# Three-layer per-batch adapter network with threshold-selected quantisation

A Trainium2 kernel in raw Bass, and a series of changes to it. Each change is traced through the code, then its result is given.

The kernel runs eight batches through a pipeline of three stages: step `s` does layer 0 and its quantisation for batch `s`, layer 2 for batch `s - 1` and the low-rank layer 3 for batch `s - 2`. SP loads inputs and weights and stores results, PE does the matmuls, and ACT writes rounded hi parts whose remainders DVE or Pool subtract into lo parts. Quantisation spreads over ACT, Pool and DVE through three rotating `cand` and `mask` buffers. In step `B` the last layer 2 reuses `w0_hi`, `w0_lo`, `x_hi` and `x_lo` for a full hi/lo split of the weights and of `x2`. Counting semaphores order every handover between engines, and Pool also waits on its own counts between some of its instructions.

## The inputs

The reference program's inputs, by name, type and shape:

~~~text
x: float32 [8, 256, 1024]
itok_B_0_2: int32 [8]
condB_thresholds: float32 [8]
condB_deltas: float32 [8]
condB_zeropoints: float32 [8]
itok_B_3_7: int32 [8]
L0_cond_W: float32 [1024, 1024]
L0_cond_lora_A: float32 [5, 1024, 32]
L0_cond_lora_B_w: float32 [1024, 32]
L2_cond_weight: float32 [8, 1024, 1024]
L3_cond_A: float32 [8, 1024, 16]
L3_cond_B: float32 [8, 16, 1024]
~~~

## The kernel

This version passes the check below.

~~~python
from contextlib import ExitStack
import concourse.bass as bass
import numpy as np
from concourse import mybir
ALU = mybir.AluOpType
ACT = mybir.ActivationFunctionType
F32 = mybir.dt.float32
F32R = mybir.dt.float32r
BF16 = mybir.dt.bfloat16
I16 = mybir.dt.int16
I32 = mybir.dt.int32
P = 128
B, S, D = 8, 256, 1024
T = D // P
BW = T * S
UW = BW // 2
CW = BW // 4
QUAD = 32
R0 = 32
R3 = 16
G = 8
TOP_LEVEL = 63.0
ROUND = 12582912.0
CANDS = 3
MASKS = 3
K_SPLIT = 2
K_WHOLE = T - K_SPLIT
STEEP = 2.0 ** 40
BELOW_ONE = 1.0 - 2.0 ** -24
POOL_GROUPS = (1, 2, 3, 4, 5, 6, 7)
def build(nc, x, labels, adapters, thresholds, deltas, zeropoints, w0, a0, b0, w2, b3, a3, out):
    with ExitStack() as ctx:
        def sb(name, shape, dt):
            return ctx.enter_context(nc.sbuf_tensor(name, shape, dt))
        def ps(name, shape):
            return ctx.enter_context(nc.psum_tensor(name, shape, F32))
        def sem(name):
            return ctx.enter_context(nc.semaphore(name))
        w0_hi = sb("w0_hi", [P, T, T * P], F32R)
        w0_lo = sb("w0_lo", [P, T, T * P], F32R)
        w2_sb = sb("w2_sb", [P, T, T * P], F32)
        w2_hi = sb("w2_hi", [P, 2, 2, K_SPLIT * P], F32R)
        w2_lo = sb("w2_lo", [P, 2, 2, K_SPLIT * P], F32R)
        x2_hi = sb("x2_hi", [P, K_SPLIT * S], F32R)
        x2_lo = sb("x2_lo", [P, K_SPLIT * S], F32R)
        x_raw = sb("x_raw", [P, BW], F32)
        x_hi = sb("x_hi", [P, 2, BW], F32R)
        x_lo = sb("x_lo", [P, 2, BW], F32R)
        a0_raw = sb("a0_raw", [P, T, R0], F32)
        a0_split = sb("a0_split", [P, T, 4, R0], F32R)
        b0_split = sb("b0_split", [P, D], F32R)
        low_split = sb("low_split", [P, S], F32R)
        magnitude = sb("magnitude", [P, UW], F32)
        cand = sb("cand", [P, CANDS, UW], F32)
        mask = sb("mask", [P, MASKS, UW], BF16)
        x2 = sb("x2", [P, 2, BW], F32)
        x3 = sb("x3", [P, BW], F32)
        result = sb("result", [P, 2, CW], F32)
        b3_raw = sb("b3_raw", [P, T, R3], F32)
        b3_wide = sb("b3_wide", [P, T, 4, QUAD], F32)
        a3_raw = sb("a3_raw", [P, D], F32)
        a3_split = sb("a3_split", [P, D], F32R)
        bx_split = sb("bx_split", [P, S], F32R)
        ident = sb("ident", [P, P], F32)
        zero = sb("zero", [P, 1], F32)
        table_warmup = sb("table_warmup", [P, 1], F32)
        thr = sb("thr", [P, G], F32)
        delta = sb("delta", [P, G], F32)
        zp = sb("zp", [P, G], F32)
        sorted_thr = sb("sorted_thr", [P, G], F32)
        thr_bias = sb("thr_bias", [P, G], F32)
        inv_delta = sb("inv_delta", [P, G], F32)
        top = sb("top", [P, G], F32)
        lower = sb("lower", [P, G], F32)
        upper = sb("upper", [P, G], F32)
        label_ids = sb("label_ids", [1, B], I32)
        adapter_ids = sb("adapter_ids", [1, B], I32)
        l0_ps = ps("l0_ps", [P, 2, UW])
        l2_ps = ps("l2_ps", [P, 2, CW])
        l3_ps = ps("l3_ps", [P, CW])
        bx_ps = ps("bx_ps", [P, CW])
        ids_loaded = sem("ids_loaded")
        params_loaded = sem("params_loaded")
        b0_loaded = sem("b0_loaded")
        w0_loaded = [sem(f"w0_loaded{o}") for o in range(T)]
        x_loaded = sem("x_loaded")
        a0_loaded = sem("a0_loaded")
        w2_loaded = [sem(f"w2_loaded{q}") for q in range(4)]
        b3_loaded = sem("b3_loaded")
        a3_loaded = sem("a3_loaded")
        out_stored = [sem(f"out_stored{q}") for q in range(4)]
        ident_zeroed = sem("ident_zeroed")
        ident_ready = sem("ident_ready")
        gaps_zeroed = sem("gaps_zeroed")
        param_step = sem("param_step")
        sp_waited = sem("sp_waited")
        dve_waited = sem("dve_waited")
        pool_waited = sem("pool_waited")
        diag_added = sem("diag_added")
        w0_hi_done = sem("w0_hi_done")
        w0_split_done = sem("w0_split_done")
        b0_hi_done = sem("b0_hi_done")
        b0_split_done = sem("b0_split_done")
        x_hi_done = sem("x_hi_done")
        x_split_done = sem("x_split_done")
        a0_hi_done = sem("a0_hi_done")
        a0_split_done = sem("a0_split_done")
        low_done = sem("low_done")
        low_hi_done = sem("low_hi_done")
        low_split_done = sem("low_split_done")
        l0_done = sem("l0_done")
        mag_done = sem("mag_done")
        rounded = sem("rounded")
        masked = sem("masked")
        scaled_dve = sem("scaled_dve")
        scaled_pool = sem("scaled_pool")
        clipped = sem("clipped")
        merged = sem("merged")
        zeroed = sem("zeroed")
        x2_done = sem("x2_done")
        l2_done = sem("l2_done")
        x3_done = sem("x3_done")
        x2_hi_done = sem("x2_hi_done")
        x2_split_done = sem("x2_split_done")
        w2_hi_done = sem("w2_hi_done")
        w2_split_done = sem("w2_split_done")
        last_x2_hi_done = sem("last_x2_hi_done")
        last_x2_split_done = sem("last_x2_split_done")
        last_w2_hi_done = sem("last_w2_hi_done")
        last_w2_split_pool = sem("last_w2_split_pool")
        last_w2_split_done = sem("last_w2_split_done")
        b3_done = sem("b3_done")
        a3_hi_done = sem("a3_hi_done")
        a3_split_done = sem("a3_split_done")
        bx_done = sem("bx_done")
        bx_hi_done = sem("bx_hi_done")
        bx_split_done = sem("bx_split_done")
        l3_done = sem("l3_done")
        out_done = sem("out_done")
        pool_share = len(POOL_GROUPS)
        dve_share = G - pool_share
        def all_steps(engine, step):
            step(0, 0, True, False, False)
            step(1, 1, True, True, False)
            with engine.Fori(1, B // 2 - 1) as pair:
                s = pair * 2
                step(s, 0, True, True, True)
                step(s + 1, 1, True, True, True)
            step(B - 2, 0, True, True, True)
            step(B - 1, 1, True, True, True)
            step(B, 0, False, True, True)
            step(B + 1, 1, False, False, True)
        def first(s):
            return isinstance(s, int) and s == 0
        def has_next(s):
            return not (isinstance(s, int) and s >= B - 1)
        def w2_split_at(s):
            return ((0, 6), (1, 0)) if isinstance(s, int) and s == 1 else ((1, 2), (1, 4))
        def low_rank_at(s):
            if first(s):
                return 0, 6
            return (1, 4) if isinstance(s, int) and s == 1 else (1, 6)
        def l0_unit(s, half):
            if isinstance(s, int) and s == 1 and half == 1:
                return l2_ps[:, :, :].rearrange("p n w -> p (n w)")
            return l0_ps[:, half, :]
        def l2_bank(s, q):
            if isinstance(s, int) and s == 1:
                return l0_ps[:, 1, (q % 2) * CW:(q % 2 + 1) * CW]
            return l2_ps[:, q % 2, :]
        def l3_bank(s, q):
            if isinstance(s, int) and s >= B:
                return l0_ps[:, q // 2, (q % 2) * CW:(q % 2 + 1) * CW]
            return l3_ps[:, :]
        def result_chunk(s, parity, q):
            if isinstance(s, int) and s >= B:
                return x2[:, parity, q * CW:(q + 1) * CW]
            return result[:, q % 2, :]
        block = ctx.enter_context(nc.Block())
        @block.sync
        def _(sp):
            def load_x(n):
                sp.dma_start(x_raw[:, :], x[bass.ds(n, 1)].rearrange("b p w -> p (b w)")).then_inc(x_loaded, 16)
            def load_a0(n):
                label = sp.value_load(label_ids[0:1, bass.ds(n, 1)], min_val=0, max_val=a0.shape[0] - 1)
                sp.dma_start(a0_raw[:, :, :].rearrange("p k r -> p (k r)"),
                             a0[bass.ds(label, 1)].rearrange("l p w -> p (l w)")).then_inc(a0_loaded, 16)
            for q in range(4):
                sp.sem_inc(out_stored[q], 1)
            load_x(0)
            sp.dma_start(w2_sb[:, 0, :], w0[0]).then_inc(w0_loaded[0], 16)
            sp.dma_start(label_ids[:, :], labels.rearrange("(a n) -> a n", a=1)).then_inc(ids_loaded, 16)
            sp.dma_start(adapter_ids[:, :], adapters.rearrange("(a n) -> a n", a=1)).then_inc(ids_loaded, 16)
            sp.dma_start(w2_sb[:, 1, :], w0[1]).then_inc(w0_loaded[1], 16)
            sp.wait_ge(ids_loaded, 2 * 16)
            load_a0(0)
            for q in range(4):
                sp.dma_start(a3_raw[q * QUAD:(q + 1) * QUAD, :], b0).then_inc(b0_loaded, 16)
            sp.dma_start(w2_sb[:, 2, :], w0[2]).then_inc(w0_loaded[2], 16)
            for dst, src in ((thr, thresholds), (delta, deltas), (zp, zeropoints)):
                sp.dma_start(dst[:, :], src.rearrange("(a n) -> a n", a=1).to_broadcast([P, G]))\
                  .then_inc(params_loaded, 16)
            for o in range(3, T):
                sp.dma_start(w2_sb[:, o, :], w0[o]).then_inc(w0_loaded[o], 16)
            sp.wait_ge(x_split_done, 1)
            load_x(1)
            sp.wait_ge(a0_split_done, 1)
            load_a0(1)
            def step(s, parity, stage_a, stage_b, stage_c):
                if stage_a and not first(s) and has_next(s):
                    sp.wait_ge(x_split_done, s + 1)
                    sp.sem_inc(sp_waited, 1)
                    load_x(s + 1)
                    sp.wait_ge(a0_split_done, s + 1)
                    sp.sem_inc(sp_waited, 1)
                    load_a0(s + 1)
                if stage_b:
                    adapter = sp.value_load(adapter_ids[0:1, bass.ds(s - 1, 1)], min_val=0, max_val=b3.shape[0] - 1)
                    if stage_c:
                        sp.wait_ge(b3_done, s - 1)
                        sp.sem_inc(sp_waited, 1)
                        sp.wait_ge(a3_split_done, (s - 1) * 2)
                        sp.sem_inc(sp_waited, 1)
                    else:
                        sp.wait_ge(gaps_zeroed, 2)
                    sp.dma_start(b3_raw[:, :, :].rearrange("p k r -> p (k r)"),
                                 b3[bass.ds(adapter, 1)].rearrange("l p w -> p (l w)")).then_inc(b3_loaded, 16)
                    for q in range(4):
                        sp.dma_start(a3_raw[q * QUAD:q * QUAD + R3, :],
                                     a3[bass.ds(adapter, 1)].rearrange("l r w -> r (l w)")).then_inc(a3_loaded, 16)
                if stage_a:
                    adapter = sp.value_load(adapter_ids[0:1, bass.ds(s, 1)], min_val=0, max_val=b3.shape[0] - 1)
                for q in range(4):
                    if stage_a:
                        if first(s):
                            sp.wait_ge(w0_split_done, 2 * q + 2)
                        else:
                            sp.wait_ge(l2_done, (s - 1) * 4 + (q + 1))
                            sp.sem_inc(sp_waited, 1)
                        sp.dma_start(w2_sb[:, 2 * q:2 * q + 2, :],
                                     w2[bass.ds(adapter, 1), q].rearrange("l p o w -> p (l o) w"))\
                          .then_inc(w2_loaded[q], 16)
                    if stage_c:
                        sp.wait_ge(out_done, (s - 2) * 4 + (q + 1))
                        sp.sem_inc(sp_waited, 1)
                        sp.dma_start(out[bass.ds(s - 2, 1), q].rearrange("b p w -> p (b w)"),
                                     result_chunk(s, parity, q)).then_inc(out_stored[q], 16)
            all_steps(sp, step)
            for q in range(4):
                sp.wait_ge(out_stored[q], 16 * B + 1)
        @block.gpsimd
        def _(pool):
            pool.memset(ident[:, :], 0.0).then_inc(ident_zeroed, 1)
            pool.wait_ge(ident_zeroed, 1)
            pool.affine_select(out=ident[:, :], in_=ident[:, :], compare_op=ALU.not_equal, fill=1.0,
                               base=0, pattern=[[-1, P]], channel_multiplier=1).then_inc(ident_ready, 1)
            pool.memset(zero[:, :], 0.0).then_inc(ident_ready, 1)
            pool.memset(b3_wide[:, :, :, :], 0.0).then_inc(gaps_zeroed, 1)
            pool.wait_ge(b0_split_done, 1)
            pool.memset(a3_raw[:, :], 0.0).then_inc(gaps_zeroed, 1)
            def rescale(s, half, stage_b):
                if stage_b and (half, 0) in w2_split_at(s):
                    split_w2(s, 3)
                for k in POOL_GROUPS:
                    c = cand[:, k % CANDS, :]
                    pool.wait_ge(rounded, (s * 2 + half) * G + (k + 1))
                    pool.sem_inc(pool_waited, 1)
                    pool.tensor_scalar(c, c, -ROUND, delta[:, k:k + 1], ALU.add, ALU.mult)\
                        .then_inc(scaled_pool, 1)
                    if stage_b and (half, k) in w2_split_at(s):
                        split_w2(s, 2 + w2_split_at(s).index((half, k)))
            def split_w2(s, q):
                pool.wait_ge(w2_hi_done, (s - 1) * 4 + (q + 1))
                pool.sem_inc(pool_waited, 1)
                pool.tensor_tensor(w2_lo[:, q % 2, :, :], w2_sb[:, 2 * q:2 * q + 2, K_WHOLE * P:],
                                   w2_hi[:, q % 2, :, :].bitcast(F32), ALU.subtract).then_inc(w2_split_done, 1)
            def step(s, parity, stage_a, stage_b, stage_c):
                if stage_a and stage_b:
                    split_w2(s, 0)
                    split_w2(s, 1)
                if stage_c:
                    pool.wait_ge(b3_loaded, (s - 1) * 16)
                    if not stage_b:
                        pool.wait_ge(bx_done, s - 2)
                    pool.sem_inc(pool_waited, 1)
                    pool.tensor_copy(b3_wide[:, :, :, 0:R3],
                                     b3_raw[:, :, :].unsqueeze(2).to_broadcast([P, T, 4, R3])).then_inc(b3_done, 1)
                    if not stage_a and stage_b:
                        for o in range(2):
                            pool.wait_ge(last_w2_hi_done, o + 1)
                            pool.tensor_tensor(w0_lo[:, o, :], w2_sb[:, o, :], w0_hi[:, o, :].bitcast(F32), ALU.subtract)\
                                .then_inc(last_w2_split_pool, 1)
                    pool.wait_ge(a3_hi_done, s - 1)
                    pool.wait_ge(b3_done, s - 1)
                    if not stage_a:
                        pool.wait_ge(last_w2_split_pool, 2)
                    for n, q in enumerate((1, 3)):
                        rows = slice(q * QUAD, q * QUAD + R3)
                        pool.tensor_tensor(a3_split[rows, :], a3_raw[rows, :],
                                           a3_split[rows, :].bitcast(F32), ALU.subtract)\
                            .then_inc(a3_split_done, 1)
                        pool.wait_ge(a3_split_done, (s - 2) * 2 + (n + 1))
                if stage_a:
                    rescale(s, 0, stage_b)
                    rescale(s, 1, stage_b)
            pool.wait_ge(params_loaded, 3 * 16)
            all_steps(pool, step)
        @block.scalar
        def _(act):
            def split_w0(o):
                act.wait_ge(diag_added, o + 1)
                act.activation(w0_hi[:, o, :], w2_sb[:, o, :], ACT.Copy).then_inc(w0_hi_done, 1)
            def split_batch(s, parity):
                act.wait_ge(x_loaded, (s + 1) * 16)
                act.activation(x_hi[:, parity, :], x_raw[:, :], ACT.Copy).then_inc(x_hi_done, 1)
                if first(s):
                    split_w0(0)
                act.wait_ge(a0_loaded, (s + 1) * 16)
                act.activation(a0_split[:, :, :, :], a0_raw[:, :, :].unsqueeze(2).to_broadcast([P, T, 4, R0]),
                               ACT.Copy).then_inc(a0_hi_done, 1)
            def low_rank_hi(s):
                act.wait_ge(low_done, s + 1)
                if not first(s):
                    act.wait_ge(l0_done, s * 2)
                act.activation(low_split[:, :], bx_ps[:, 0:S], ACT.Copy).then_inc(low_hi_done, 1)
            act.wait_ge(ident_ready, 2)
            act.activation(table_warmup[:, :], zero[:, :], ACT.Abs)
            split_batch(0, 0)
            for o in range(T):
                if o > 0:
                    split_w0(o)
                else:
                    act.wait_ge(b0_loaded, 4 * 16)
                    act.activation(b0_split[:, :], a3_raw[:, :], ACT.Copy, scale=0.5).then_inc(b0_hi_done, 1)
                if o == 1:
                    low_rank_hi(0)
            def split_bx(s):
                act.wait_ge(bx_done, s - 1)
                act.activation(bx_split[:, :], bx_ps[:, 0:S], ACT.Copy).then_inc(bx_hi_done, 1)
            def split_x2(s, parity):
                if not (isinstance(s, int) and s == 1):
                    act.wait_ge(l2_done, (s - 1) * 4)
                act.wait_ge(x2_done, s * 2)
                act.activation(x2_hi[:, :], x2[:, 1 - parity, K_WHOLE * S:], ACT.Copy).then_inc(x2_hi_done, 1)
            def split_w2(s, q):
                if not (isinstance(s, int) and s == 1 and q < 2):
                    act.wait_ge(l2_done, (s - 1) * 4 + (q - 1))
                act.wait_ge(w2_loaded[q], s * 16)
                act.activation(w2_hi[:, q % 2, :, :], w2_sb[:, 2 * q:2 * q + 2, K_WHOLE * P:], ACT.Copy)\
                   .then_inc(w2_hi_done, 1)
            def last_split_w2(o):
                act.wait_ge(w2_loaded[o // 2], 16 * B)
                act.activation(w0_hi[:, o, :], w2_sb[:, o, :], ACT.Copy).then_inc(last_w2_hi_done, 1)
            def quantise(s, half, parity, stage_b, stage_c):
                unit = s * 2 + half
                src = l0_unit(s, half)
                act.wait_ge(l0_done, 4 if isinstance(s, int) and s == 1 else unit + 1)
                if not (first(s) and half == 0):
                    act.wait_ge(masked, unit * G)
                act.activation(magnitude[:, :], src, ACT.Abs).then_inc(mag_done, 1)
                def candidate(k):
                    if k >= CANDS:
                        act.wait_ge(merged, unit * G + (k - CANDS + 1))
                    elif not (first(s) and half == 0):
                        act.wait_ge(merged, unit * G - (G - 1 - k) % CANDS)
                    act.activation(cand[:, k % CANDS, :], src, ACT.Identity, bias=ROUND,
                                   scale=inv_delta[:, k:k + 1]).then_inc(rounded, 1)
                def test(j):
                    if j >= MASKS:
                        act.wait_ge(merged, unit * G + (j - MASKS + 2))
                    elif not (first(s) and half == 0):
                        if j == 0:
                            act.wait_ge(merged, unit * G)
                        elif j == 1:
                            act.wait_ge(zeroed, unit)
                    act.activation(mask[:, j % MASKS, :], magnitude[:, :], ACT.Relu, bias=thr_bias[:, j:j + 1],
                                   scale=-STEEP * BELOW_ONE).then_inc(masked, 1)
                if stage_b and (half, 0) in w2_split_at(s):
                    split_w2(s, 3)
                candidate(0)
                candidate(1)
                if half == 0 and stage_b:
                    split_x2(s, parity)
                act.wait_ge(mag_done, unit + 1)
                for k in range(2, G):
                    test(k - 2)
                    candidate(k)
                    if k == 2 and half == 0 and stage_c:
                        split_bx(s)
                    if stage_b and (half, k) in w2_split_at(s):
                        split_w2(s, 2 + w2_split_at(s).index((half, k)))
                    if first(s) and half == 0 and k == 2:
                        split_batch(1, 1)
                    if (half, k) == low_rank_at(s) and has_next(s):
                        low_rank_hi(s + 1)
                test(G - 2)
                test(G - 1)
            def step(s, parity, stage_a, stage_b, stage_c):
                if stage_c:
                    act.wait_ge(a3_loaded, (s - 1) * 64)
                    if not stage_b:
                        act.wait_ge(l3_done, (s - 2) * 4)
                    else:
                        act.wait_ge(l2_done, (s - 1) * 4)
                    act.activation(a3_split[:, :], a3_raw[:, :], ACT.Copy).then_inc(a3_hi_done, 1)
                    if not stage_b:
                        split_bx(s)
                if stage_b and not stage_a:
                    act.wait_ge(l0_done, 2 * B)
                    for half in range(2):
                        cols = slice(half * UW, (half + 1) * UW)
                        last_split_w2(half)
                        act.wait_ge(x2_done, 2 * B - 1 + half)
                        act.activation(x_hi[:, 1 - parity, cols], x2[:, 1 - parity, cols], ACT.Copy)\
                           .then_inc(last_x2_hi_done, 1)
                    split_bx(s)
                    for o in range(2, T):
                        last_split_w2(o)
                if stage_a:
                    if stage_b:
                        split_w2(s, 0)
                        split_w2(s, 1)
                    quantise(s, 0, parity, stage_b, stage_c)
                    if not first(s) and has_next(s):
                        act.wait_ge(l0_done, s * 2)
                        split_batch(s + 1, 1 - parity)
                    quantise(s, 1, parity, stage_b, stage_c)
            act.wait_ge(param_step, 6)
            all_steps(act, step)
        @block.vector
        def _(dve):
            def split_batch(s, parity):
                dve.wait_ge(x_hi_done, s + 1)
                dve.tensor_tensor(x_lo[:, parity, :], x_raw[:, :], x_hi[:, parity, :].bitcast(F32),
                                  ALU.subtract).then_inc(x_split_done, 1)
                if first(s):
                    split_w0(0)
                dve.wait_ge(a0_hi_done, s + 1)
                dve.tensor_tensor(a0_split[:, :, 2, :], a0_raw[:, :, :], a0_split[:, :, 2, :].bitcast(F32),
                                  ALU.subtract).then_inc(a0_split_done, 1)
            def low_rank_lo(s):
                rows = slice(3 * QUAD, 4 * QUAD)
                dve.wait_ge(low_hi_done, s + 1)
                dve.tensor_tensor(low_split[rows, :], bx_ps[rows, 0:S], low_split[rows, :].bitcast(F32),
                                  ALU.subtract).then_inc(low_split_done, 1)
            dve.wait_ge(ident_ready, 2)
            def add_diag(o):
                dve.wait_ge(w0_loaded[o], 16)
                d = w2_sb[:, o, o * P:(o + 1) * P]
                dve.tensor_tensor(d, d, ident[:, :], ALU.add).then_inc(diag_added, 1)
            def split_w0(o):
                if o + 1 < T:
                    add_diag(o + 1)
                dve.wait_ge(w0_hi_done, o + 1)
                dve.tensor_tensor(w0_lo[:, o, :], w2_sb[:, o, :], w0_hi[:, o, :].bitcast(F32),
                                  ALU.subtract).then_inc(w0_split_done, 1)
            add_diag(0)
            split_batch(0, 0)
            for o in range(T):
                if o > 0:
                    split_w0(o)
                else:
                    rows = slice(QUAD, 2 * QUAD)
                    dve.wait_ge(b0_hi_done, 1)
                    dve.scalar_tensor_tensor(b0_split[rows, :], a3_raw[rows, :], 0.5,
                                             b0_split[rows, :].bitcast(F32), ALU.mult, ALU.subtract)\
                        .then_inc(b0_split_done, 1)
                if o == 1:
                    low_rank_lo(0)
            def split_w2(o):
                dve.wait_ge(last_w2_hi_done, o + 1)
                dve.tensor_tensor(w0_lo[:, o, :], w2_sb[:, o, :], w0_hi[:, o, :].bitcast(F32), ALU.subtract)\
                   .then_inc(last_w2_split_done, 1)
            def split_bx(s):
                rows = slice(2 * QUAD, 4 * QUAD)
                dve.wait_ge(bx_hi_done, s - 1)
                dve.tensor_tensor(bx_split[rows, :], bx_ps[rows, 0:S], bx_split[rows, :].bitcast(F32),
                                  ALU.subtract).then_inc(bx_split_done, 1)
            dve.wait_ge(params_loaded, 3 * 16)
            dve.max(sorted_thr[:, :], thr[:, :]).then_inc(param_step, 1)
            dve.reciprocal(inv_delta[:, :], delta[:, :]).then_inc(param_step, 1)
            dve.tensor_scalar(top[:, :], zp[:, :], -1.0, TOP_LEVEL, ALU.mult, ALU.add).then_inc(param_step, 1)
            dve.scalar_tensor_tensor(lower[:, :], zp[:, :], -1.0, delta[:, :], ALU.mult, ALU.mult)\
                .then_inc(param_step, 1)
            dve.wait_ge(param_step, 3)
            dve.tensor_tensor(upper[:, :], top[:, :], delta[:, :], ALU.mult).then_inc(param_step, 1)
            dve.tensor_scalar(thr_bias[:, :], sorted_thr[:, :], STEEP, 1e-30, ALU.mult, ALU.add)\
                .then_inc(param_step, 1)
            dve.wait_ge(param_step, 6)
            def finish_chunk(s, parity, q, stage_c):
                cols = slice(q * CW, (q + 1) * CW)
                if stage_c:
                    if not (isinstance(s, int) and s >= B):
                        if q < 2:
                            dve.wait_ge(out_stored[q + 2], (s - 2) * 16 + 1)
                        else:
                            dve.wait_ge(out_stored[q - 2], (s - 1) * 16 + 1)
                    dve.wait_ge(l3_done, (s - 2) * 4 + (q + 1))
                    dve.tensor_tensor(result_chunk(s, parity, q), l3_bank(s, q), x3[:, cols], ALU.add)\
                       .then_inc(out_done, 1)
            def drain_chunk(s, parity, q, stage_b, stage_c):
                cols = slice(q * CW, (q + 1) * CW)
                if stage_b:
                    if stage_c:
                        dve.wait_ge(out_done, (s - 2) * 4 + (q + 1))
                    dve.wait_ge(l2_done, (s - 1) * 4 + (q + 1))
                    dve.tensor_tensor(x3[:, cols], l2_bank(s, q), x2[:, 1 - parity, cols],
                                      ALU.add).then_inc(x3_done, 1)
            def split_x2(s, parity):
                dve.wait_ge(x2_hi_done, s)
                dve.tensor_tensor(x2_lo[:, :], x2[:, 1 - parity, K_WHOLE * S:], x2_hi[:, :].bitcast(F32),
                                  ALU.subtract).then_inc(x2_split_done, 1)
            def quantise(s, half, parity, stage_b, stage_c):
                unit = s * 2 + half
                y = x2[:, parity, half * UW:(half + 1) * UW]
                def scale(k):
                    if k not in POOL_GROUPS:
                        c = cand[:, k % CANDS, :]
                        dve.wait_ge(rounded, unit * G + (k + 1))
                        dve.tensor_scalar(c, c, -ROUND, delta[:, k:k + 1], ALU.add, ALU.mult)\
                            .then_inc(scaled_dve, 1)
                def clip(k):
                    c = cand[:, k % CANDS, :]
                    before = sum(1 for n in POOL_GROUPS if n < k)
                    if k in POOL_GROUPS:
                        dve.wait_ge(scaled_pool, unit * pool_share + (before + 1))
                    else:
                        dve.wait_ge(scaled_dve, unit * dve_share + (k - before + 1))
                    if k == 0:
                        dve.tensor_scalar(y, c, lower[:, k:k + 1], upper[:, k:k + 1], ALU.max, ALU.min)\
                            .then_inc(merged, 1)
                    else:
                        dve.tensor_scalar(c, c, lower[:, k:k + 1], upper[:, k:k + 1], ALU.max, ALU.min)\
                            .then_inc(clipped, 1)
                def merge(k):
                    dve.wait_ge(masked, unit * G + k)
                    dve.wait_ge(clipped, unit * (G - 1) + k)
                    dve.sem_inc(dve_waited, 1)
                    dve.copy_predicated(y, mask[:, (k - 1) % MASKS, :].bitcast(I16), cand[:, k % CANDS, :])\
                        .then_inc(merged, 1)
                drain_at = ((0, G), (1, 3), (1, 5), (1, G)) if stage_c else ((0, 6), (0, G), (1, 2), (1, 5))
                finish_at = ((0, 5), (0, G), (1, 3), (1, 5))
                def chunks_after(k):
                    for q in range(4):
                        if drain_at[q] == (half, k):
                            drain_chunk(s, parity, q, stage_b, stage_c)
                        if finish_at[q] == (half, k):
                            finish_chunk(s, parity, q, stage_c)
                if not (isinstance(s, int) and s < 2):
                    dve.wait_ge(x3_done, (s - 1) * 4)
                scale(0)
                scale(1)
                clip(0)
                clip(1)
                if half == 0 and stage_b:
                    split_x2(s, parity)
                for k in range(2, G):
                    scale(k)
                    dve.wait_ge(merged, unit * G + (k - 1))
                    merge(k - 1)
                    clip(k)
                    if k == 3 and half == 0 and stage_c:
                        split_bx(s)
                    chunks_after(k)
                    if first(s) and half == 0 and k == 2:
                        split_batch(1, 1)
                    if (half, k) == low_rank_at(s) and has_next(s):
                        low_rank_lo(s + 1)
                dve.wait_ge(merged, unit * G + (G - 1))
                merge(G - 1)
                chunks_after(G)
                dve.wait_ge(masked, unit * G + G)
                dve.wait_ge(merged, unit * G + G)
                dve.sem_inc(dve_waited, 1)
                dve.copy_predicated(y, mask[:, (G - 1) % MASKS, :].bitcast(I16), zero[:, :].to_broadcast([P, UW]))\
                    .then_inc(zeroed, 1)
                dve.wait_ge(zeroed, unit + 1)
                dve.tensor_tensor(y, l0_unit(s, half), y, ALU.add).then_inc(x2_done, 1)
            def step(s, parity, stage_a, stage_b, stage_c):
                if stage_a:
                    quantise(s, 0, parity, stage_b, stage_c)
                    if not first(s) and has_next(s):
                        split_batch(s + 1, 1 - parity)
                    quantise(s, 1, parity, stage_b, stage_c)
                else:
                    if stage_b:
                        for half in range(2):
                            cols = slice(half * UW, (half + 1) * UW)
                            dve.wait_ge(last_x2_hi_done, half + 1)
                            dve.tensor_tensor(x_lo[:, 1 - parity, cols], x2[:, 1 - parity, cols],
                                              x_hi[:, 1 - parity, cols].bitcast(F32), ALU.subtract)\
                               .then_inc(last_x2_split_done, 1)
                    split_bx(s)
                    if stage_b:
                        split_w2(2)
                        split_w2(3)
                    for q in range(4):
                        finish_chunk(s, parity, q, stage_c)
                    drain_chunk(s, parity, 0, stage_b, stage_c)
                    for q in range(1, 4):
                        if stage_b and q < 3:
                            split_w2(2 * q + 2)
                            split_w2(2 * q + 3)
                        drain_chunk(s, parity, q, stage_b, stage_c)
            all_steps(dve, step)
        @block.tensor
        def _(pe):
            def layer0(s, parity, half, tiles):
                for i in tiles:
                    o = half * (T // 2) + i
                    dst = l0_unit(s, half)[:, i * S:(i + 1) * S]
                    if i == 0 and not first(s) and not (isinstance(s, int) and s == 1 and half == 1):
                        pe.wait_ge(x2_done, s * 2 + (half - 1))
                    if first(s):
                        pe.wait_ge(w0_hi_done, o + 1)
                        if i == 0:
                            pe.wait_ge(x_hi_done, 1)
                    start = True
                    for w, v in ((w0_hi, x_hi), (w0_hi, x_lo), (w0_lo, x_hi)):
                        if first(s) and w is w0_lo:
                            pe.wait_ge(w0_split_done, o + 1)
                        if first(s) and o == 0 and v is x_lo:
                            pe.wait_ge(x_split_done, 1)
                        for k in range(T):
                            nc.tensor.matmul(dst, w[:, o, k * P:(k + 1) * P], v[:, parity, k * S:(k + 1) * S],
                                             start=start, stop=False)
                            start = False
                    if first(s) and o == 0:
                        low_rank0(0, 0)
                    if i == 0:
                        pe.wait_ge(low_split_done, s + 1)
                        if first(s):
                            pe.wait_ge(b0_split_done, 1)
                    last = nc.tensor.matmul(dst, b0_split[:, o * P:(o + 1) * P], low_split[:, :],
                                            start=False, stop=True)
                if i == T // 2 - 1:
                    last.then_inc(l0_done, 1)
            def low_rank0(s, parity):
                pe.wait_ge(x_split_done, s + 1)
                pe.wait_ge(a0_split_done, s + 1)
                for v in (x_hi, x_lo):
                    for k in range(T):
                        last = nc.tensor.matmul(bx_ps[:, 0:S], a0_split[:, k, :, :].rearrange("p q r -> p (q r)"),
                                                v[:, parity, k * S:(k + 1) * S],
                                                start=(v is x_hi and k == 0), stop=(v is x_lo and k == T - 1))
                last.then_inc(low_done, 1)
            def low_rank3(s, parity):
                pe.wait_ge(b3_done, s - 1)
                for k in range(T):
                    if k % 2 == 0:
                        pe.wait_ge(x3_done, (s - 2) * 4 + (k // 2 + 1))
                    last = nc.tensor.matmul(bx_ps[:, 0:S], b3_wide[:, k, :, :].rearrange("p q r -> p (q r)"),
                                            x3[:, k * S:(k + 1) * S], start=(k == 0), stop=(k == T - 1))
                last.then_inc(bx_done, 1)
            def layer3(s, q, shared_bank):
                if q == 0:
                    pe.wait_ge(bx_split_done, s - 1)
                    pe.wait_ge(a3_split_done, (s - 1) * 2)
                if shared_bank:
                    pe.wait_ge(out_done, (s - 2) * 4 + q)
                for i in range(2):
                    o = 2 * q + i
                    last = nc.tensor.matmul(l3_bank(s, q)[:, i * S:(i + 1) * S], a3_split[:, o * P:(o + 1) * P],
                                            bx_split[:, :], start=True, stop=True)
                last.then_inc(l3_done, 1)
            def last_layer2(parity, dst, o):
                for w, v, v_done in ((w0_hi, x_hi, last_x2_hi_done), (w0_lo, x_hi, last_x2_hi_done),
                                     (w0_hi, x_lo, last_x2_split_done)):
                    if w is w0_hi:
                        pe.wait_ge(last_w2_hi_done, o + 1)
                    elif o < 2:
                        pe.wait_ge(last_w2_split_pool, o + 1)
                    else:
                        pe.wait_ge(last_w2_split_done, o - 1)
                    for k in range(T):
                        if o == 0 and k % (T // 2) == 0:
                            pe.wait_ge(v_done, k // (T // 2) + 1)
                        last = nc.tensor.matmul(dst, w[:, o, k * P:(k + 1) * P], v[:, 1 - parity, k * S:(k + 1) * S],
                                                start=(v is x_hi and w is w0_hi and k == 0),
                                                stop=(v is x_lo and k == T - 1))
                return last
            def layer2(s, parity, q):
                pe.wait_ge(w2_loaded[q], s * 16)
                if q == 0:
                    pe.wait_ge(x2_done, s * 2)
                if not (isinstance(s, int) and s == 1 and q < 2):
                    pe.wait_ge(x3_done, (s - 1) * 4 + (q - 1))
                for i in range(2):
                    o = 2 * q + i
                    dst = l2_bank(s, q)[:, i * S:(i + 1) * S]
                    if isinstance(s, int) and s == B:
                        last = last_layer2(parity, dst, o)
                        continue
                    for k in range(K_WHOLE):
                        nc.tensor.matmul(dst, w2_sb[:, o, k * P:(k + 1) * P], x2[:, 1 - parity, k * S:(k + 1) * S],
                                         start=(k == 0), stop=False)
                    if i == 0:
                        pe.wait_ge(w2_split_done, (s - 1) * 4 + (q + 1))
                        if q == 0:
                            pe.wait_ge(x2_split_done, s)
                    for w, v in ((w2_hi, x2_hi), (w2_lo, x2_hi), (w2_hi, x2_lo)):
                        for k in range(K_SPLIT):
                            last = nc.tensor.matmul(dst, w[:, q % 2, i, k * P:(k + 1) * P], v[:, k * S:(k + 1) * S],
                                                    start=False, stop=(v is x2_lo and k == K_SPLIT - 1))
                last.then_inc(l2_done, 1)
            def step(s, parity, stage_a, stage_b, stage_c):
                if isinstance(s, int) and s == 1:
                    layer0(s, parity, 1, range(4))
                if stage_a:
                    layer0(s, parity, 0, range(4))
                if stage_c:
                    low_rank3(s, parity)
                if stage_a and not (isinstance(s, int) and s == 1):
                    layer0(s, parity, 1, range(4))
                if stage_a:
                    for q in range(4):
                        if q == 3 and has_next(s):
                            low_rank0(s + 1, 1 - parity)
                        if stage_c:
                            layer3(s, q, q > 0)
                        if stage_b:
                            layer2(s, parity, q)
                else:
                    if stage_b:
                        layer2(s, parity, 0)
                    for q in range(4):
                        layer3(s, q, False)
                    if stage_b:
                        for q in range(1, 4):
                            layer2(s, parity, q)
            all_steps(pe, step)
def kernel(x, itok_B_0_2, condB_thresholds, condB_deltas, condB_zeropoints, itok_B_3_7, L0_cond_W,
           L0_cond_lora_A, L0_cond_lora_B_w, L2_cond_weight, L3_cond_A, L3_cond_B):
    import concourse.bacc as bacc
    from concourse.bass_utils import run_bass_kernel_spmd
    def tiles_of_weights(w):
        w = np.asarray(w)
        lead = w.shape[:-2]
        n = len(lead)
        w = w.reshape(*lead, T, P, T, P)
        return np.ascontiguousarray(w.transpose(*range(n), n, n + 3, n + 2, n + 1)).reshape(*lead, T, P, T * P)
    x = np.asarray(x)
    arrays = {
        "x": x.reshape(B, S, T, P).transpose(0, 3, 2, 1).reshape(B, P, BW),
        "labels": np.asarray(itok_B_0_2),
        "adapters": np.asarray(itok_B_3_7),
        "thresholds": np.asarray(condB_thresholds),
        "deltas": np.asarray(condB_deltas),
        "zeropoints": np.asarray(condB_zeropoints),
        "w0": tiles_of_weights(L0_cond_W),
        "a0": np.asarray(L0_cond_lora_A).reshape(-1, T, P, R0).transpose(0, 2, 1, 3).reshape(-1, P, T * R0),
        "b0": np.asarray(L0_cond_lora_B_w).T,
        "w2": tiles_of_weights(L2_cond_weight).reshape(-1, 4, 2, P, T * P).transpose(0, 1, 3, 2, 4),
        "b3": np.asarray(L3_cond_B).reshape(-1, R3, T, P).transpose(0, 3, 2, 1).reshape(-1, P, T * R3),
        "a3": np.asarray(L3_cond_A).transpose(0, 2, 1),
    }
    arrays = {name: np.ascontiguousarray(a) for name, a in arrays.items()}
    nc = bacc.Bacc("TRN2", target_bir_lowering=False, num_devices=1, dynamic_dma_scratch_size=1024)
    args = [nc.dram_tensor(name, a.shape, mybir.dt.from_np(a.dtype), kind="ExternalInput").ap()
            for name, a in arrays.items()]
    out = nc.dram_tensor("out", (B, 4, P, CW), F32, kind="ExternalOutput").ap()
    build(nc, *args, out)
    got = run_bass_kernel_spmd(nc, [arrays], core_ids=[0]).results[0]["out"]
    return np.ascontiguousarray(got.reshape(B, 4, P, 2, S).transpose(0, 4, 1, 3, 2)).reshape(B, S, D)
~~~

## The check

Each version is built for the chip and then run in the instruction-level simulator with its race detector on. The run must end, and the outputs must be finite and agree with the reference within bounds. A version can fail by a data race (a PSUM bank conflict among them), a semaphore race, a deadlock, NaN or inf, wrong values, a read of memory that it has not written, or a refusal by the build. The simulator fills memory that was never written with NaN and refuses most reads of bytes that still belong to an earlier tile.

## Change 1, to the kernel above

~~~diff
--- before.py
+++ after.py
@@ -127,7 +127,6 @@
         last_x2_hi_done = sem("last_x2_hi_done")
         last_x2_split_done = sem("last_x2_split_done")
         last_w2_hi_done = sem("last_w2_hi_done")
-        last_w2_split_pool = sem("last_w2_split_pool")
         last_w2_split_done = sem("last_w2_split_done")
         b3_done = sem("b3_done")
         a3_hi_done = sem("a3_hi_done")
@@ -289,11 +288,9 @@
                         for o in range(2):
                             pool.wait_ge(last_w2_hi_done, o + 1)
                             pool.tensor_tensor(w0_lo[:, o, :], w2_sb[:, o, :], w0_hi[:, o, :].bitcast(F32), ALU.subtract)\
-                                .then_inc(last_w2_split_pool, 1)
+                                .then_inc(last_w2_split_done, 1)
                     pool.wait_ge(a3_hi_done, s - 1)
                     pool.wait_ge(b3_done, s - 1)
-                    if not stage_a:
-                        pool.wait_ge(last_w2_split_pool, 2)
                     for n, q in enumerate((1, 3)):
                         rows = slice(q * QUAD, q * QUAD + R3)
                         pool.tensor_tensor(a3_split[rows, :], a3_raw[rows, :],
@@ -389,7 +386,7 @@
                         split_bx(s)
                     if stage_b and (half, k) in w2_split_at(s):
                         split_w2(s, 2 + w2_split_at(s).index((half, k)))
-                    if first(s) and half == 0 and k == 2:
+                    if first(s) and half == 0 and k == 3:
                         split_batch(1, 1)
                     if (half, k) == low_rank_at(s) and has_next(s):
                         low_rank_hi(s + 1)
@@ -562,7 +559,7 @@
                     if k == 3 and half == 0 and stage_c:
                         split_bx(s)
                     chunks_after(k)
-                    if first(s) and half == 0 and k == 2:
+                    if first(s) and half == 0 and k == 3:
                         split_batch(1, 1)
                     if (half, k) == low_rank_at(s) and has_next(s):
                         low_rank_lo(s + 1)
@@ -666,12 +663,7 @@
             def last_layer2(parity, dst, o):
                 for w, v, v_done in ((w0_hi, x_hi, last_x2_hi_done), (w0_lo, x_hi, last_x2_hi_done),
                                      (w0_hi, x_lo, last_x2_split_done)):
-                    if w is w0_hi:
-                        pe.wait_ge(last_w2_hi_done, o + 1)
-                    elif o < 2:
-                        pe.wait_ge(last_w2_split_pool, o + 1)
-                    else:
-                        pe.wait_ge(last_w2_split_done, o - 1)
+                    pe.wait_ge(last_w2_split_done if w is w0_lo else last_w2_hi_done, o + 1)
                     for k in range(T):
                         if o == 0 and k % (T // 2) == 0:
                             pe.wait_ge(v_done, k // (T // 2) + 1)
~~~

The change drops last_w2_split_pool, has Pool and DVE both increment last_w2_split_done, removes Pool's wait before its a3_split subtractions, and moves split_batch(1, 1) from k == 2 to k == 3. Two things are to be checked: whether each last_w2_split_done count awaited in last_layer2 implies that w0_lo tile o is written, and whether Pool's a3_split subtractions need no ordering after its w0_lo writes.

Pool adds 1 to `last_w2_split_done` for each of `w0_lo` tiles 0 and 1, DVE adds 1 for each of tiles 2 to 7, and PE waits for `o + 1`. DVE's `split_w2(2)` waits for `last_w2_hi_done` at 3 behind `split_bx`, and neither names Pool's subtractions. PE's wait for 1 can be met by DVE while tile 0 is unwritten, which is a fault.

In step `B` Pool's subtraction for tile 1 reads all 128 partitions, core 2 taking 32 to 47. Behind it stand `pool.wait_ge(a3_hi_done, s - 1)`, an ACT count, and `pool.wait_ge(b3_done, s - 1)`, the count of a copy issued ahead of both subtractions. Then `q` = 1 reads `a3_raw[rows, :]` on partitions 32 to 47 alone.

The Trainium skill's GPSIMD page says consecutive Pool instructions are no barrier between Q7 cores. It also gives core k partitions 16k to 16k+15 of every instruction, so the sixteen-row instruction, counted from its own first row, falls to core 0, which can read those partitions while core 2 still does. This pair is adjacent on Pool's queue, whereas DVE's first increment needs ACT's third weight copy, so this race is met first.

Verdict: it fails with a data race.

Result: the version failed with a data race.

~~~text
RaceCondition: Serialization hazard (Pool instruction with Q7 core 2 reading SBUF partitions 32-47 then Pool instruction with Q7 core 0 reading SBUF partitions 32-47): the earlier instruction is Pool instruction #171 and engine Pool is only synchronized with Pool instructions through #169 when the current instruction issues; two Q7 cores both reading, or both writing, the same 16 SBUF partitions at the same time can corrupt data and hang the Pool engine (seen on trn2 hardware). Make the Pool engine wait for the earlier instruction's completion before it issues the current one.
Earlier instruction:
[cut]
~~~

## Change 2, to the kernel above

~~~diff
--- before.py
+++ after.py
@@ -127,7 +127,6 @@
         last_x2_hi_done = sem("last_x2_hi_done")
         last_x2_split_done = sem("last_x2_split_done")
         last_w2_hi_done = sem("last_w2_hi_done")
-        last_w2_split_pool = sem("last_w2_split_pool")
         last_w2_split_done = sem("last_w2_split_done")
         b3_done = sem("b3_done")
         a3_hi_done = sem("a3_hi_done")
@@ -289,11 +288,11 @@
                         for o in range(2):
                             pool.wait_ge(last_w2_hi_done, o + 1)
                             pool.tensor_tensor(w0_lo[:, o, :], w2_sb[:, o, :], w0_hi[:, o, :].bitcast(F32), ALU.subtract)\
-                                .then_inc(last_w2_split_pool, 1)
+                                .then_inc(last_w2_split_done, 1)
                     pool.wait_ge(a3_hi_done, s - 1)
                     pool.wait_ge(b3_done, s - 1)
                     if not stage_a:
-                        pool.wait_ge(last_w2_split_pool, 2)
+                        pool.wait_ge(last_w2_split_done, 2)
                     for n, q in enumerate((1, 3)):
                         rows = slice(q * QUAD, q * QUAD + R3)
                         pool.tensor_tensor(a3_split[rows, :], a3_raw[rows, :],
@@ -389,7 +388,7 @@
                         split_bx(s)
                     if stage_b and (half, k) in w2_split_at(s):
                         split_w2(s, 2 + w2_split_at(s).index((half, k)))
-                    if first(s) and half == 0 and k == 2:
+                    if first(s) and half == 0 and k == 3:
                         split_batch(1, 1)
                     if (half, k) == low_rank_at(s) and has_next(s):
                         low_rank_hi(s + 1)
@@ -562,7 +561,7 @@
                     if k == 3 and half == 0 and stage_c:
                         split_bx(s)
                     chunks_after(k)
-                    if first(s) and half == 0 and k == 2:
+                    if first(s) and half == 0 and k == 3:
                         split_batch(1, 1)
                     if (half, k) == low_rank_at(s) and has_next(s):
                         low_rank_lo(s + 1)
@@ -666,12 +665,7 @@
             def last_layer2(parity, dst, o):
                 for w, v, v_done in ((w0_hi, x_hi, last_x2_hi_done), (w0_lo, x_hi, last_x2_hi_done),
                                      (w0_hi, x_lo, last_x2_split_done)):
-                    if w is w0_hi:
-                        pe.wait_ge(last_w2_hi_done, o + 1)
-                    elif o < 2:
-                        pe.wait_ge(last_w2_split_pool, o + 1)
-                    else:
-                        pe.wait_ge(last_w2_split_done, o - 1)
+                    pe.wait_ge(last_w2_split_done if w is w0_lo else last_w2_hi_done, o + 1)
                     for k in range(T):
                         if o == 0 and k % (T // 2) == 0:
                             pe.wait_ge(v_done, k // (T // 2) + 1)
~~~

The change replaces last_w2_split_pool with last_w2_split_done, which Pool and DVE then both increment and PE and Pool wait on, and moves split_batch(1, 1) from k == 2 to k == 3. Two things are to be checked: whether last_w2_split_done reaching o + 1 in last_layer2 implies that w0_lo tile o is written, and whether Pool's wait for 2 implies that its own two tiles are finished.

In step `B`, `last_w2_split_done` receives two increments from Pool, for `w0_lo` tiles 0 and 1, and six from DVE's `split_w2`, for tiles 2 to 7. At `o` = 0 PE waits for 1. DVE's first increment comes from `split_w2(2)`, which follows the `x_lo` halves and `split_bx(s)` and waits for `last_w2_hi_done` at 3. Those waits lead to ACT and, through `bx_done`, to Pool's `b3_done` copy, which Pool issues ahead of its two subtractions. DVE's first line that needs PE's last layer 2, in `finish_chunk`, stands behind `split_w2(3)`.

So DVE's increment is ordered neither behind Pool's tile 0 nor behind PE's wait, and either engine can satisfy that wait. With DVE's first, PE multiplies a `w0_lo` tile 0 that still holds layer 0's remainders. This is a race on the semaphore.

Pool's wait for 2 has the same fault: one Pool and one DVE increment make 2 while tile 1 is unfinished. PE's threshold of 1 is reached before 2, so it breaks first.

Verdict: it fails with a semaphore race.

Result: the version failed with a semaphore race.

~~~text
SemaphoreRace: DVE (I-3090) increments semaphore 161:last_w2_split_done from 2 to 3 and is not ordered after PE (I-5230)'s wait for it >= 1, which can be met by Pool (I-1197) (incremented it to 1) and also by this update: on hardware the wait may pass after either.
~~~

## Change 3, to the kernel above

~~~diff
--- before.py
+++ after.py
@@ -25,6 +25,7 @@
 MASKS = 3
 K_SPLIT = 2
 K_WHOLE = T - K_SPLIT
+SPLIT_1_AFTER = 4
 STEEP = 2.0 ** 40
 BELOW_ONE = 1.0 - 2.0 ** -24
 POOL_GROUPS = (1, 2, 3, 4, 5, 6, 7)
@@ -127,7 +128,6 @@
         last_x2_hi_done = sem("last_x2_hi_done")
         last_x2_split_done = sem("last_x2_split_done")
         last_w2_hi_done = sem("last_w2_hi_done")
-        last_w2_split_pool = sem("last_w2_split_pool")
         last_w2_split_done = sem("last_w2_split_done")
         b3_done = sem("b3_done")
         a3_hi_done = sem("a3_hi_done")
@@ -285,15 +285,8 @@
                     pool.sem_inc(pool_waited, 1)
                     pool.tensor_copy(b3_wide[:, :, :, 0:R3],
                                      b3_raw[:, :, :].unsqueeze(2).to_broadcast([P, T, 4, R3])).then_inc(b3_done, 1)
-                    if not stage_a and stage_b:
-                        for o in range(2):
-                            pool.wait_ge(last_w2_hi_done, o + 1)
-                            pool.tensor_tensor(w0_lo[:, o, :], w2_sb[:, o, :], w0_hi[:, o, :].bitcast(F32), ALU.subtract)\
-                                .then_inc(last_w2_split_pool, 1)
                     pool.wait_ge(a3_hi_done, s - 1)
                     pool.wait_ge(b3_done, s - 1)
-                    if not stage_a:
-                        pool.wait_ge(last_w2_split_pool, 2)
                     for n, q in enumerate((1, 3)):
                         rows = slice(q * QUAD, q * QUAD + R3)
                         pool.tensor_tensor(a3_split[rows, :], a3_raw[rows, :],
@@ -334,6 +327,8 @@
                     act.activation(b0_split[:, :], a3_raw[:, :], ACT.Copy, scale=0.5).then_inc(b0_hi_done, 1)
                 if o == 1:
                     low_rank_hi(0)
+                if o == SPLIT_1_AFTER:
+                    split_batch(1, 1)
             def split_bx(s):
                 act.wait_ge(bx_done, s - 1)
                 act.activation(bx_split[:, :], bx_ps[:, 0:S], ACT.Copy).then_inc(bx_hi_done, 1)
@@ -389,7 +384,7 @@
                         split_bx(s)
                     if stage_b and (half, k) in w2_split_at(s):
                         split_w2(s, 2 + w2_split_at(s).index((half, k)))
-                    if first(s) and half == 0 and k == 2:
+                    if first(s) and half == 0 and k == 3:
                         split_batch(1, 1)
                     if (half, k) == low_rank_at(s) and has_next(s):
                         low_rank_hi(s + 1)
@@ -407,15 +402,11 @@
                         split_bx(s)
                 if stage_b and not stage_a:
                     act.wait_ge(l0_done, 2 * B)
-                    for half in range(2):
-                        cols = slice(half * UW, (half + 1) * UW)
-                        last_split_w2(half)
-                        act.wait_ge(x2_done, 2 * B - 1 + half)
-                        act.activation(x_hi[:, 1 - parity, cols], x2[:, 1 - parity, cols], ACT.Copy)\
-                           .then_inc(last_x2_hi_done, 1)
-                    split_bx(s)
+                    act.wait_ge(x2_done, 2 * B)
+                    act.activation(x_hi[:, 1 - parity, :], x2[:, 1 - parity, :], ACT.Copy).then_inc(last_x2_hi_done, 1)
                     for o in range(2, T):
-                        last_split_w2(o)
+                        act.wait_ge(w2_loaded[o // 2], 16 * B)
+                        act.activation(w0_hi[:, o, :], w2_sb[:, o, :], ACT.Copy).then_inc(last_w2_hi_done, 1)
                 if stage_a:
                     if stage_b:
                         split_w2(s, 0)
@@ -467,8 +458,10 @@
                         .then_inc(b0_split_done, 1)
                 if o == 1:
                     low_rank_lo(0)
+                if o == SPLIT_1_AFTER:
+                    split_batch(1, 1)
             def split_w2(o):
-                dve.wait_ge(last_w2_hi_done, o + 1)
+                dve.wait_ge(last_w2_hi_done, o - 1)
                 dve.tensor_tensor(w0_lo[:, o, :], w2_sb[:, o, :], w0_hi[:, o, :].bitcast(F32), ALU.subtract)\
                    .then_inc(last_w2_split_done, 1)
             def split_bx(s):
@@ -562,8 +555,6 @@
                     if k == 3 and half == 0 and stage_c:
                         split_bx(s)
                     chunks_after(k)
-                    if first(s) and half == 0 and k == 2:
-                        split_batch(1, 1)
                     if (half, k) == low_rank_at(s) and has_next(s):
                         low_rank_lo(s + 1)
                 dve.wait_ge(merged, unit * G + (G - 1))
@@ -583,15 +574,11 @@
                         split_batch(s + 1, 1 - parity)
                     quantise(s, 1, parity, stage_b, stage_c)
                 else:
-                    if stage_b:
-                        for half in range(2):
-                            cols = slice(half * UW, (half + 1) * UW)
-                            dve.wait_ge(last_x2_hi_done, half + 1)
-                            dve.tensor_tensor(x_lo[:, 1 - parity, cols], x2[:, 1 - parity, cols],
-                                              x_hi[:, 1 - parity, cols].bitcast(F32), ALU.subtract)\
-                               .then_inc(last_x2_split_done, 1)
                     split_bx(s)
                     if stage_b:
+                        dve.wait_ge(last_x2_hi_done, 1)
+                        dve.tensor_tensor(x_lo[:, 1 - parity, :], x2[:, 1 - parity, :],
+                                          x_hi[:, 1 - parity, :].bitcast(F32), ALU.subtract).then_inc(last_x2_split_done, 1)
                         split_w2(2)
                         split_w2(3)
                     for q in range(4):
@@ -666,12 +653,7 @@
             def last_layer2(parity, dst, o):
                 for w, v, v_done in ((w0_hi, x_hi, last_x2_hi_done), (w0_lo, x_hi, last_x2_hi_done),
                                      (w0_hi, x_lo, last_x2_split_done)):
-                    if w is w0_hi:
-                        pe.wait_ge(last_w2_hi_done, o + 1)
-                    elif o < 2:
-                        pe.wait_ge(last_w2_split_pool, o + 1)
-                    else:
-                        pe.wait_ge(last_w2_split_done, o - 1)
+                    pe.wait_ge(last_w2_split_done if w is w0_lo else last_w2_hi_done, o + 1)
                     for k in range(T):
                         if o == 0 and k % (T // 2) == 0:
                             pe.wait_ge(v_done, k // (T // 2) + 1)
~~~

The change removes the last batch's tile 0 and 1 splits and ACT's split_bx there, does x_hi and x_lo whole, and re-places split_batch(1, 1). Two things are to be checked: whether the last_w2_hi_done, last_w2_split_done and last_x2_hi_done counts that last_layer2 awaits are reached with their tiles written, and whether ACT and DVE run split_bx and split_batch equally often for each batch.

In step `B` ACT's `for o in range(2, T):` adds 6 to `last_w2_hi_done`, DVE's `split_w2` adds 6 to `last_w2_split_done`, and the single `x_hi` copy adds 1 to `last_x2_hi_done`. `last_layer2` awaits up to 8, 8 and 2. At `o` = 0, `k` = 4 PE waits for a second `last_x2_hi_done` that never comes, a deadlock in step 8.

ACT runs `split_bx` in steps 2 to 7 and 9, DVE in steps 2 to 9. ACT runs `split_batch(1, 1)` twice, at `if o == SPLIT_1_AFTER:` and at `k == 3` of the first `quantise`; DVE runs it only at the former.

DVE's run brings `x_split_done` to 2, and its last `split_w0` lets SP finish step 0. SP's step 1 then passes `sp.wait_ge(x_split_done, s + 1)`, and `load_x(2)` writes `x_raw`, raising `x_loaded` to 48. ACT's second copy waits for 32, already met by batch 1, so its read of `x_raw` races with that load. This happens in ACT's step 0, long before step 8.

Verdict: it fails with a data race.

Result: the version failed with a data race.

~~~text
RaceCondition: Single-core race (core 0)
READ(x_raw) without proper synchronization with prior op WRITE(x_raw) that updates x_loaded to 48, but this READ only waited on x_loaded >= 32. The prior op is SDMA packets on HWDGE queue of SP (qSPDynamicHW) engines 0,1,2,3,4,5,6,7,8,9,10,11,12,13,14,15 (#25 on engine 0).
Prior Instruction I-141 :  SP DMACopy out=[dt.float32@x_raw_set:[[2048, 128], [1, 2048]]] in=[dt.float32@x_set+524288:[[2048, 128], [1, 2048]]] queue=qSPDynamicHW mode=Copy oob_is_err=True cce_op=AluOpType.bypass single_packet=False ant_dge_precooked=True  update:S[x_loaded]+=16
Current Instruction I-1256 : ACT Activation wait:S[x_loaded]>=32 out=[dt.float32r@x_hi_set+2048:[[4096, 128], [1, 2048]]] in=[dt.float32@x_raw_set:[[2048, 128], [1, 2048]], 0, 1, 0] func=ActivationFunctionType.Copy  update:S[x_hi_done]++1
~~~

## Change 4, to the kernel above

~~~diff
--- before.py
+++ after.py
@@ -583,15 +583,11 @@
                         split_batch(s + 1, 1 - parity)
                     quantise(s, 1, parity, stage_b, stage_c)
                 else:
-                    if stage_b:
-                        for half in range(2):
-                            cols = slice(half * UW, (half + 1) * UW)
-                            dve.wait_ge(last_x2_hi_done, half + 1)
-                            dve.tensor_tensor(x_lo[:, 1 - parity, cols], x2[:, 1 - parity, cols],
-                                              x_hi[:, 1 - parity, cols].bitcast(F32), ALU.subtract)\
-                               .then_inc(last_x2_split_done, 1)
                     split_bx(s)
                     if stage_b:
+                        dve.wait_ge(last_x2_hi_done, 1)
+                        dve.tensor_tensor(x_lo[:, 1 - parity, :], x2[:, 1 - parity, :],
+                                          x_hi[:, 1 - parity, :].bitcast(F32), ALU.subtract).then_inc(last_x2_split_done, 1)
                         split_w2(2)
                         split_w2(3)
                     for q in range(4):
@@ -663,19 +659,15 @@
                     last = nc.tensor.matmul(l3_bank(s, q)[:, i * S:(i + 1) * S], a3_split[:, o * P:(o + 1) * P],
                                             bx_split[:, :], start=True, stop=True)
                 last.then_inc(l3_done, 1)
-            def last_layer2(parity, dst, o):
-                for w, v, v_done in ((w0_hi, x_hi, last_x2_hi_done), (w0_lo, x_hi, last_x2_hi_done),
-                                     (w0_hi, x_lo, last_x2_split_done)):
-                    if w is w0_hi:
-                        pe.wait_ge(last_w2_hi_done, o + 1)
-                    elif o < 2:
-                        pe.wait_ge(last_w2_split_pool, o + 1)
-                    else:
-                        pe.wait_ge(last_w2_split_done, o - 1)
+            def layer2_split(s, parity, q, i):
+                o = 2 * q + i
+                if o == 2:
+                    pe.wait_ge(last_x2_split_done, 1)
+                pe.wait_ge(last_w2_split_done, o - 1)
+                for w, v in ((w0_hi, x_hi), (w0_lo, x_hi), (w0_hi, x_lo)):
                     for k in range(T):
-                        if o == 0 and k % (T // 2) == 0:
-                            pe.wait_ge(v_done, k // (T // 2) + 1)
-                        last = nc.tensor.matmul(dst, w[:, o, k * P:(k + 1) * P], v[:, 1 - parity, k * S:(k + 1) * S],
+                        last = nc.tensor.matmul(l2_bank(s, q)[:, i * S:(i + 1) * S], w[:, o, k * P:(k + 1) * P],
+                                                v[:, 1 - parity, k * S:(k + 1) * S],
                                                 start=(v is x_hi and w is w0_hi and k == 0),
                                                 stop=(v is x_lo and k == T - 1))
                 return last
@@ -687,13 +679,17 @@
                     pe.wait_ge(x3_done, (s - 1) * 4 + (q - 1))
                 for i in range(2):
                     o = 2 * q + i
+                    if isinstance(s, int) and s == B and q > 0:
+                        last = layer2_split(s, parity, q, i)
+                        continue
                     dst = l2_bank(s, q)[:, i * S:(i + 1) * S]
-                    if isinstance(s, int) and s == B:
-                        last = last_layer2(parity, dst, o)
+                    whole = T if isinstance(s, int) and s == B else K_WHOLE
+                    for k in range(whole):
+                        last = nc.tensor.matmul(dst, w2_sb[:, o, k * P:(k + 1) * P],
+                                                x2[:, 1 - parity, k * S:(k + 1) * S],
+                                                start=(k == 0), stop=(k == T - 1))
+                    if whole == T:
                         continue
-                    for k in range(K_WHOLE):
-                        nc.tensor.matmul(dst, w2_sb[:, o, k * P:(k + 1) * P], x2[:, 1 - parity, k * S:(k + 1) * S],
-                                         start=(k == 0), stop=False)
                     if i == 0:
                         pe.wait_ge(w2_split_done, (s - 1) * 4 + (q + 1))
                         if q == 0:
~~~

The change computes the last batch's x_lo in one DVE instruction after split_bx, and has PE use plain w2_sb and x2 for q == 0 and layer2_split for later chunks. Two things are to be checked: whether both halves of x_hi are written before DVE's whole-width subtraction reads them, and whether layer2_split's waits cover w0_hi, w0_lo, x_hi and x_lo for every tile o it reads.

In step `B` ACT's queue holds the first `x_hi` half, then the second, then `split_bx(s)`. DVE's `dve.wait_ge(last_x2_hi_done, 1)` answers for the first half only. Ahead of it DVE runs its own `split_bx(s)`, which waits for `bx_hi_done` at 7. Steps 2 to 7 give 6, and the seventh comes from the ACT copy behind both halves. The Trainium skill's TensorE page calls ACT's queue strict FIFO, so both halves are written before DVE subtracts.

`layer2_split` handles `o` = 2 to 7. DVE's six `split_w2` calls take `last_w2_split_done` from 1 to 6 in tile order, and PE waits for `o - 1`, the write of `w0_lo` tile `o`. Each call first waited for `last_w2_hi_done` at `o + 1`, which ACT alone raises in order from tile 0, so `w0_hi` tile `o` is written as well. `last_x2_split_done` at 1 is the one whole `x_lo` write, itself after all of `x_hi`. For `q == 0`, `w2_loaded[0]` at 128 and `x2_done` at 16 cover the plain operands.

Verdict: it passes the check.

Result: the version passed the check.

## Change 5, on top of change 4

~~~diff
--- before.py
+++ after.py
@@ -25,6 +25,7 @@
 MASKS = 3
 K_SPLIT = 2
 K_WHOLE = T - K_SPLIT
+SPLIT_1_AFTER = 4
 STEEP = 2.0 ** 40
 BELOW_ONE = 1.0 - 2.0 ** -24
 POOL_GROUPS = (1, 2, 3, 4, 5, 6, 7)
@@ -389,7 +390,7 @@
                         split_bx(s)
                     if stage_b and (half, k) in w2_split_at(s):
                         split_w2(s, 2 + w2_split_at(s).index((half, k)))
-                    if first(s) and half == 0 and k == 2:
+                    if first(s) and half == 0 and k == 3:
                         split_batch(1, 1)
                     if (half, k) == low_rank_at(s) and has_next(s):
                         low_rank_hi(s + 1)
@@ -562,7 +563,7 @@
                     if k == 3 and half == 0 and stage_c:
                         split_bx(s)
                     chunks_after(k)
-                    if first(s) and half == 0 and k == 2:
+                    if first(s) and half == 0 and k == 3:
                         split_batch(1, 1)
                     if (half, k) == low_rank_at(s) and has_next(s):
                         low_rank_lo(s + 1)
@@ -583,11 +584,15 @@
                         split_batch(s + 1, 1 - parity)
                     quantise(s, 1, parity, stage_b, stage_c)
                 else:
+                    if stage_b:
+                        for half in range(2):
+                            cols = slice(half * UW, (half + 1) * UW)
+                            dve.wait_ge(last_x2_hi_done, half + 1)
+                            dve.tensor_tensor(x_lo[:, 1 - parity, cols], x2[:, 1 - parity, cols],
+                                              x_hi[:, 1 - parity, cols].bitcast(F32), ALU.subtract)\
+                               .then_inc(last_x2_split_done, 1)
                     split_bx(s)
                     if stage_b:
-                        dve.wait_ge(last_x2_hi_done, 1)
-                        dve.tensor_tensor(x_lo[:, 1 - parity, :], x2[:, 1 - parity, :],
-                                          x_hi[:, 1 - parity, :].bitcast(F32), ALU.subtract).then_inc(last_x2_split_done, 1)
                         split_w2(2)
                         split_w2(3)
                     for q in range(4):
~~~

The change returns the last batch's x_lo subtraction to two halves ahead of split_bx, moves split_batch(1, 1) from k == 2 to k == 3, and adds the constant SPLIT_1_AFTER. Two things are to be checked: whether ACT and DVE can both complete split_batch(1, 1) at k == 3 without a cyclic wait, and whether layer2_split's waits imply that both halves of x_lo are written.

At `k == 3` of the first half ACT's `candidate(3)` waits for `merged` at 1, from DVE's `clip(0)`, and raises `rounded` to 4; `test(1)` has raised `masked` to 2. DVE's `merge(2)` needs `masked` at 2, and `clip(3)` needs `scaled_pool` at 3, which Pool produces from `rounded` at 4. ACT issues all of that ahead of its `split_batch(1, 1)`. That call waits for `x_loaded` and `a0_loaded` at 32, whose loads SP issues once DVE's first `split_batch` has raised `x_split_done` and `a0_split_done` to 1. DVE then waits for ACT's `x_hi_done` and `a0_hi_done` at 2, so no circle closes.

DVE now raises `last_x2_split_done` twice, while `pe.wait_ge(last_x2_split_done, 1)` answers for one half. At `o` = 2 PE also waits for `last_w2_split_done` at 1, from `split_w2(2)`, which DVE issues behind both `x_lo` halves. The Trainium skill's TensorE page calls DVE's queue strict FIFO, so that increment means both halves are written. The second half had itself waited for `last_x2_hi_done` at 2, so `x_hi` is whole too.

Verdict: it passes the check.

Result: the version passed the check.
